# A change to a kernel

A Trainium2 kernel in Tile. Each change is traced through the code before it is run; then its result is given, and at the end why.

## The inputs

From the reference program:

~~~python
kernel_name = 'mk_prb_d2_jaxref_r4_b881b1'
~~~

The reference program's inputs, by name, type and shape:

~~~text
L0_attn_x: float32 [2, 2048, 256]
L0_attn_W_in: float32 [768, 256]
L0_attn_W_out: float32 [256, 256]
L0_attn_W_g1: float32 [128, 256]
L0_attn_W_g2: float32 [256, 128]
L0_attn_ln_w: float32 [256]
L0_ffn_weight: float32 [256, 256]
L0_ffn_bias: float32 [256]
L1_attn_Wq: float32 [256, 256]
L1_attn_bq: float32 [256]
L1_attn_Wk: float32 [256, 256]
L1_attn_bk: float32 [256]
L1_attn_Wv: float32 [256, 256]
L1_attn_bv: float32 [256]
L1_attn_Wf: float32 [256, 256]
L1_attn_bf: float32 [256]
L1_ffn_gate_W: float32 [8, 256]
L1_ffn_W_gate: float32 [8, 1024, 256]
L1_ffn_W_up: float32 [8, 1024, 256]
L1_ffn_W_down: float32 [8, 256, 1024]
~~~

## The kernel

This version passes the check below. Parts that the changes do not touch are left out, as marked.

~~~python
import math
from collections import deque
from contextlib import ExitStack
from functools import partial
from types import SimpleNamespace
import numpy as np
import concourse.bass as bass
import concourse.tile as tile
from concourse import bass_isa, mybir
from concourse._compat import with_exitstack
F32 = mybir.dt.float32
BF16 = mybir.dt.bfloat16
I32 = mybir.dt.int32
AF = mybir.ActivationFunctionType
ALU = mybir.AluOpType
AX = mybir.AxisListType
PSUM = bass.MemoryType.PSUM
P = 128
B, N, E = 2, 2048, 256
NT = B * N // P
TPB = N // P
ST = 512
NSTRIP = B * N // ST
HG = 2
# ... lines 25 to 27 left out
NG = H1 // 4
PLACES = (0, 1, 2, 3, 7, 6, 5, 4, 8, 11, 10, 9, 15, 12, 13, 14)
QT = 256
ORDERS = ((6, 7, 2, 3, 0, 1, 4, 5), (1, 0, 5, 4, 7, 6, 3, 2))
WIDE = 512
CENTER = N // 2
NEG_INF = -1.0e9
NE, FF = 8, 1024
NFC = FF // P
# ... lines 37 to 46 stand in the diff
GROWTH, TINY = 1e3, 1e-24
SPAN = 60.0
LIMIT = 16.0
SHIFT = 18.0
BEGIN = 32
LATE = 2
KR = HD + 4
VC = HD + 1
VW = H1 * VC + HR - VC
class InOrder:
    def __init__(self, tc, engine):
        self.tc, self.engine = tc, engine
    def __getattr__(self, name):
        begin = getattr(self.engine, name)
        return lambda *a, **k: self.tc.keep_in_program_order(begin(*a, **k))
class LayerNorm:
    def __init__(self, nc, pool, expo, name=""):
        self.nc, self.pool, self.expo, self.name = nc, pool, expo, name
        self.mv = self.tile("mv", [P, 4, 2])
    def tile(self, name, shape):
        name = f"ln_{name}{self.name}"
        return self.pool.tile(shape, F32, tag=name, name=name)
    def see(self, src, first, begin=lambda ins: ins):
# ... lines 70 to 92 left out
    for _ in mx_steps(nc, pool, src, v, mx_scales(nc, pool, src)):
        pass
    return v.rearrange("p (c e) -> p c e", e=E)
def mx_scales(nc, pool, src, begin=lambda ins: ins):
    nb = src.shape[1] * E // 32
    amax = pool.tile([P, nb], F32, tag="mx_amax", name="mx_amax")
    blocks = src.rearrange("p c e -> p (c e)").rearrange("p (b k) -> p b k", k=32)
    begin(nc.vector.tensor_reduce(amax, blocks, AX.X, ALU.max, apply_absolute_value=True))
# ... lines 101 to 107 left out
def mx_steps(nc, pool, src, v, scales, pin=lambda ins: ins, begin=lambda ins: ins):
    n = src.shape[1] * E
    nb = n // 32
    def blocks(t):
# ... lines 112 to 133 left out
    pin(nc.vector.scalar_tensor_tensor(nr, r, 0.125, nr, ALU.mult, ALU.add))
    nc.gpsimd.tensor_tensor(
        blocks(v), blocks(nr), nscale.unsqueeze(2).to_broadcast([P, nb, 32]), ALU.mult
    )
@with_exitstack
def two_layers(ctx: ExitStack, tc: tile.TileContext, a: dict, out: bass.AP):
    nc = tc.nc
    const = ctx.enter_context(tc.tile_pool(name="const", bufs=1))
    def load(name, shape, view=None, eng=None, dt=F32):
        t = const.tile(shape, dt, tag=name, name=name)
        (eng or nc.sync).dma_start(out=t, in_=view if view is not None else a[name])
        return t
    c = SimpleNamespace()
    c.ident = load("ident", [P, P])
    c.expo = const.tile([P, 4], F32, tag="expo", name="expo")
    nc.vector.memset(c.expo, -0.5)
    c.ones_row = const.tile([1, P], F32, tag="ones_row", name="ones_row")
    nc.vector.memset(c.ones_row, 1.0)
    c.ones_mat = const.tile([P, P], F32, tag="ones_mat", name="ones_mat")
    nc.vector.memset(c.ones_mat, 1.0)
# ... lines 154 to 161 stand in the diff
    c.normed = dram.tile([B * N, E], F32, tag="normed", name="normed")
    c.normed_v = c.normed.rearrange("(t p) e -> p t e", p=P)
    c.qk = dram.tile([2, 2, P, B * N], F32, tag="qk", name="qk")
# ... lines 165 to 183 stand in the diff
    la = keep.tile([P, NT, NE], F32, tag="la", name="la")
    norms = keep.tile([P, 1, NSTRIP], F32, tag="norms", name="norms")
    spans = keep.tile([P, NSTRIP, HG, 4, 2], F32, tag="spans", name="spans")
    operands = Operands(nc, keep, a, c)
    ready = Constants(nc, keep, a, c)
    fill = Fill(nc, keep, a, out, c)
    def besides(s):
        if s == 0:
            fill.begin()
            operands.make_first()
            ready.load()
        elif s < NSTRIP - 2:
            fill.rows(s - 1, NSTRIP - 3)
        elif s == NSTRIP - 2:
            operands.load_first()
    with tc.tile_pool(name="proj", bufs=1) as pool:
        layer0(tc, a, acc, spans, c, operands, Projections(tc, pool, a, c, norms, la), besides)
# ... lines 201 to 207 stand in the diff
    keep = ctx.enter_context(tc.tile_pool(name="gkeep", bufs=1))
    acc = keep.tile([P, NT, E], F32, tag="acc", name="acc")
    xn2T = keep.tile([P, 2, B * N], F32, tag="xn2T", name="xn2T")
    la = keep.tile([P, NT, NE], F32, tag="la", name="la")
    general_layer0(tc, a, acc, xn2T, la, c)
    later = ctx.enter_context(tc.tile_pool(name="glater", bufs=1))
    fill = Fill(nc, later, a, out, c)
    fill.begin()
    fill.rows(0, 1)
    routing = Routing(nc, nc.vector, later, a, c)
    routing.load()
    general_attention(tc, a, acc, xn2T, la, c, routing)
    for s in range(NSTRIP):
# ... lines 221 to 227 stand in the diff
        self.spare = pool.tile([P, RW], F32, tag="spare", name="spare")
    def begin(self):
        self.nc.sync.dma_start(out=self.spare, in_=self.a["spare"])
        self.nc.sync.dma_start(out=self.out[SPARE:, :], in_=self.spare[:, 0:E])
    def rows(self, part, parts):
        n = ROWS // P
        part = slice(part * n // parts, (part + 1) * n // parts)
        self.nc.sync.dma_start(
            out=self.c.table.rearrange("(n p) r -> p n r", p=P)[:, part, :],
            in_=self.spare.unsqueeze(1).to_broadcast([P, part.stop - part.start, RW]),
        )
class Constants:
    def __init__(self, nc, pool, a, c):
        self.nc, self.a, self.bf = nc, a, c.half_bias
        self.shift, self.mask, self.wf, self.bv, self.bvb, self.pi, self.grown = (
            pool.tile(shape, F32, tag=name, name=name)
            for name, shape in (
                ("shift", [P, 1]), ("keepmask", [P, 2, P]), ("cwf", [P, 2, E]), ("bv", [P, 2]),
                ("bvb", [P, 2, P]), ("pi", [P, NT, NE]), ("grown", [P, 1]),
            )
        )
    def load(self):
        nc, a = self.nc, self.a
        nc.vector.memset(self.shift, -SHIFT)
        nc.sync.dma_start(out=self.mask, in_=a["keepmask"])
        nc.sync.dma_start(out=self.wf, in_=a["cwf"].rearrange("(c p) o -> p c o", p=P))
        nc.sync.dma_start(out=self.bv, in_=a["bv"].rearrange("(c p) -> p c", p=P))
        nc.sync.dma_start(out=self.bf, in_=a["bf"].unsqueeze(0).to_broadcast([P, E]))
class Operands:
    def __init__(self, nc, pool, a, c):
        self.nc, self.a, self.c = nc, a, c
        self.heads, self.values = {}, {}
        self.pool = pool
        self.room = pool.tile([P, 2 * N], F32, tag="qk0", name="qk0")
        self.first_values = pool.tile([P, TPB, 7 * VC + HR], F32, tag="va0", name="va0")
    def make(self, pool, g):
# ... lines 264 to 268 left out
        for j, name in enumerate(("brows_q", "brows_k")):
            for h in range(4):
                at = h * HR + HD
# ... lines 272 to 274 left out
    def load(self, b, g):
        tokens = slice(b * N, (b + 1) * N)
        for h in range(4):
            row = (g * 4 + h) * HD
            for j in range(2):
                self.nc.sync.dma_start(
                    out=self.heads[g][h * HR : h * HR + HD, j, :],
                    in_=self.c.qk[j, row // P, row % P : row % P + HD, tokens],
                )
    def load_values(self, b, way, va):
        at = way * 8 * VC
# ... lines 286 to 300 left out
class Projections:
    def __init__(self, tc, pool, a, c, norms, la):
        self.tc, self.nc, self.c, self.norms, self.la = tc, tc.nc, c, norms, la
        self.pool, self.a = pool, a
        self.rows = pool.tile([P, 4, VW], F32, tag="v17", name="v17")
        self.nc.gpsimd.memset(self.rows, 0.0)
        self.nc.gpsimd.memset(self.by_head[:, :, :, HD : HD + 1], 1.0)
    def load(self):
        nc, pool, a = self.nc, self.pool, self.a
        def load(name, shape, view):
            t = pool.tile(shape, F32, tag=name, name=name)
            nc.sync.dma_start(out=t, in_=view)
            return t
        def columns(name):
            return load(name, [P, 2], a[name].rearrange("(g p) -> p g", p=P))
        self.w = [
            load(name, [P, 2, E], a[name].rearrange("(c p) o -> p c o", p=P))
            for name in ("cwq", "cwk")
        ]
        self.wv = load("wvg", [P, 2, E + NE], a["wvg"].rearrange("(c p) o -> p c o", p=P))
        self.bias = [columns("bq"), columns("bk")]
        self.own_f = load("own", [P, HR], a["own"])
    def prepare(self):
# ... lines 324 to 326 left out
        self.own = self.pool.tile([P, HR], BF16, tag="own_bf", name="own_bf")
# ... lines 328 to 354 left out
        ps = psum.tile([P, ST], F32, tag="mm", name="norm_ps")
# ... lines 356 to 379 left out
def layer0(ctx, tc, a, acc, spans, c, operands, projections, besides):
    nc = tc.nc
    ident, expo = c.ident, c.expo
    w = ctx.enter_context(tc.tile_pool(name="l0w", bufs=1))
    p1 = ctx.enter_context(tc.tile_pool(name="l0p1", bufs=1))
    p2 = ctx.enter_context(tc.tile_pool(name="l0p2", bufs=2))
# ... lines 386 to 398 left out
    def load(name, t, view, eng):
        if isinstance(t, list):
            t = w.tile(t, F32, tag=name, name=name)
        eng.dma_start(out=t, in_=view)
        return t
# ... lines 404 to 436 left out
    def tiles(t):
# ... lines 438 to 455 left out
    class Strip:
        def __init__(self, s):
            self.s = s
            self.ts = slice(4 * s, 4 * s + 4)
            self.x = acc[:, self.ts, :]
            self.first = s % (NSTRIP // B) == 0
            self.last = (s + 1) % (NSTRIP // B) == 0
            self.factors = {}
            self.early = s < 3
# ... lines 465 to 475 left out
        def values_gates(self):
# ... lines 477 to 479 left out
            for n in range(4):
# ... lines 481 to 493 left out
                if n % 2:
                    part = self.soft[:, n - 1 : n + 1, :]
# ... lines 496 to 553 left out
        def keys(self):
            self.kt = p2.tile([P, 4, E], F32, tag="kt", name="kt", bufs=1)
            for n2 in range(2):
# ... lines 557 to 562 left out
                part = self.kt[:, 2 * n2 : 2 * n2 + 2, :]
# ... lines 564 to 574 left out
        def gates_end(self):
            self.gate = p2.tile([P, 4, E], F32, tag="gate", name="gate", bufs=1)
            for n2 in range(2):
# ... lines 578 to 581 left out
                part = self.gate[:, 2 * n2 : 2 * n2 + 2, :]
# ... lines 583 to 631 left out
        def keep(self, n):
            nonlocal kept
            if not (self.last and n == 3):
                kept = p2.tile([P, HG, P], F32, tag="sum", name="kept")
                for h in range(HG):
                    nc.scalar.mul(kept[:, h, :], state[:, h, :], self.to_next(n)[:, h : h + 1])
# ... lines 638 to 684 left out
            self.onT = p2.tile([P, 2, ST], F32, tag="onT", name="onT", bufs=1)
# ... lines 686 to 741 left out
        after = strips[s + 1] if s + 1 < NSTRIP else None
        later = strips[s + 2] if s + 2 < NSTRIP else None
        before = strips[s - 1] if s else None
# ... lines 745 to 782 left out
        for _ in quantise:
# ... lines 784 to 812 left out
    ident, expo, ones_row, x_in, normed_v = c.ident, c.expo, c.ones_row, c.x_in, c.normed_v
    w = ctx.enter_context(tc.tile_pool(name="l0w", bufs=1))
    p1 = ctx.enter_context(tc.tile_pool(name="l0p1", bufs=1))
    p2 = ctx.enter_context(tc.tile_pool(name="l0p2", bufs=2))
# ... lines 817 to 821 left out
    def load(name, shape, view, eng, dt=F32):
        t = w.tile(shape, dt, tag=name, name=name)
        eng.dma_start(out=t, in_=view)
        return t
# ... lines 826 to 848 left out
        ps = ps_m.tile([P, 2, P], F32, tag="mm", name="wtr")
# ... lines 850 to 894 left out
        ps = ps_m.tile([P, ST], F32, tag="mm", name="g1_ps")
# ... lines 896 to 898 left out
        gate = p2.tile([P, 4, E], F32, tag="gate", name="gate", bufs=1)
# ... lines 900 to 916 left out
        def products(ql, kl, level):
            ps = ps_a.tile([P, HG * 4, P], F32, tag="a", name="a_ps")
            for hc in range(HG * 4):
                h, c = divmod(hc, 4)
                nc.tensor.matmul(
                    ps[:, hc, :], lhsT=kl[:, h, c * P : (c + 1) * P],
                    rhs=ql[:, h, c * P : (c + 1) * P], start=True, stop=True,
                )
            nc.vector.copy_predicated(
                attn, lvl[:, level : level + 1, :].to_broadcast([P, HG * 4, P]), ps
            )
# ... lines 928 to 990 left out
        onT = p2.tile([P, 2, ST], F32, tag="onT", name="onT", bufs=1)
# ... lines 992 to 1014 left out
        xT = xn2T[:, :, s * ST : (s + 1) * ST]
# ... lines 1016 to 1024 left out
class Sinkhorn:
    def __init__(self, nc, pool, psum, la, ones_mat):
        self.nc, self.pool, self.psum, self.la, self.ones_mat = nc, pool, psum, la, ones_mat
        self.done = 0
        self.csum = None
# ... lines 1030 to 1036 left out
    def rows(self):
        nc, pool, la, exp, take = self.nc, self.pool, self.la, self.exp, self.take
        if self.done == SINKHORN_ITERS:
            return
        first = self.done == 0
# ... lines 1042 to 1072 left out
def general_attention(ctx, tc, a, acc, xn2T, la, c, routing):
    nc = tc.nc
    ident, ones_row, ones_mat = c.ident, c.ones_row, c.ones_mat
    w = ctx.enter_context(tc.tile_pool(name="l1w", bufs=1))
    p2 = ctx.enter_context(tc.tile_pool(name="l1p2", bufs=2))
# ... lines 1078 to 1080 left out
    def load(name, shape, view, eng):
        t = w.tile(shape, F32, tag=name, name=name)
        eng.dma_start(out=t, in_=view)
        return t
# ... lines 1085 to 1178 left out
    def attend(g, qt, qa, ka, va):
# ... lines 1180 to 1218 left out
        o_sb = p2.tile([P, ST], F32, tag="o_sb", name="o_sb")
# ... lines 1220 to 1239 left out
    steps = [(b, g, qt) for b in range(B) for g in range(NG) for qt in range(N // ST)]
    operands = {}
# ... lines 1242 to 1248 left out
    for n, (b, g, qt) in enumerate(steps):
# ... lines 1250 to 1255 left out
        o_sb = attend(g, qt, *operands[b, g])
# ... lines 1257 to 1270 left out
    for _ in sends:
        pass
class DirectSinkhorn:
    def __init__(self, nc, vector, pool, psum, la, pi, grown, ones_mat):
        self.nc, self.vector = nc, vector
        self.pool, self.psum, self.ones_mat = pool, psum, ones_mat
        self.la, self.pi, self.grown = la, pi, grown
    def steps(self):
        nc, vector, pool, pi = self.nc, self.vector, self.pool, self.pi
        full = [P, NT, NE]
# ... lines 1281 to 1318 left out
        while n > 1:
            half = n // 2
# ... lines 1321 to 1326 left out
def _units():
    tiles = QT // P
# ... lines 1329 to 1341 left out
    rows = []
    for r in range(4):
        row = deque()
# ... lines 1345 to 1348 left out
    done, begun = [[None] * len(parts) for _ in range(4)], set()
    while any(rows):
        this = len(units)
        left, masks = [deque() for _ in range(4)], []
        for r, row in enumerate(rows):
            at = 0
            while row and at < WIDE:
# ... lines 1356 to 1358 left out
                first = (r, n) not in begun
# ... lines 1360 to 1368 left out
                if not found:
                    done[r][n] = this
                    row.popleft()
                left[r].append((r, *parts[n], kb, q0, q0 + now, at, first, not found))
                if diagonal is not None:
                    m0, m1 = max(diagonal, 0), min(diagonal + P, now)
                    if m0 < m1:
                        masks.append((r, parts[n][0][1], at + m0, m1 - m0, m0 - diagonal))
                at += now
        widths = [sum(piece[5] - piece[4] for piece in pieces) for pieces in left]
        taken, pieces = [0] * 4, []
        while any(left):
            r = min((r for r in range(4) if left[r]), key=lambda r: taken[r])
            piece = left[r].popleft()
            taken[r] += piece[5] - piece[4]
            pieces.append(piece)
        ended = [part for n, part in enumerate(parts)
                 if all(d[n] is not None for d in done) and max(d[n] for d in done) == this]
        units.append((pieces, widths, masks, ended))
# ... lines 1388 to 1394 stand in the diff
    p2 = ctx.enter_context(tc.tile_pool(name="ap2", bufs=2))
    ps_o = ctx.enter_context(tc.tile_pool(name="aps_o", bufs=1, space=PSUM))
    ps_m = ctx.enter_context(tc.tile_pool(name="aps_m", bufs=7, space=PSUM))
    ident = c.ident
    values = operands.values
    other_values = w.tile([P, TPB, 7 * VC + HR], F32, tag="va1", name="va1")
    shift, mask, wf, pi, grown = ready.shift, ready.mask, ready.wf, ready.pi, ready.grown
    for g in (2, 3):
        operands.make(w, g)
        operands.load(0, g)
    operands.load_values(0, 1, other_values)
    routing.load()
    def value_bias():
        vector.tensor_copy(ready.bvb, ready.bv.unsqueeze(2).to_broadcast([P, 2, P]))
        yield
        ps = ps_m.tile([P, E], F32, tag="mm", name="b_ps")
        for e in range(2):
            nc.tensor.matmul(
                ps, lhsT=ready.bvb[:, e, :], rhs=wf[:, e, :], start=e == 0, stop=e == 1
            )
        vector.tensor_tensor(c.half_bias, c.half_bias, ps, ALU.add)
# ... lines 1416 to 1421 left out
    def decide():
# ... lines 1423 to 1432 left out
        small = p2.tile([P, 1], F32, tag="small", name="small")
# ... lines 1434 to 1442 left out
        ps = ps_m.tile([1, P + 1], F32, tag="mm", name="d_ps")
# ... lines 1444 to 1447 left out
        row = p2.tile([1, P + 1], F32, tag="drow", name="drow")
# ... lines 1449 to 1461 left out
    attended, begun = {}, set()
    def normalise(b, way, qt, o_sb):
        half, i = qt // 2, qt % 2
        if (b, way, half) not in attended:
            attended[b, way, half] = p2.tile([P, 4, P], F32, tag="on", name="on")
        on = attended[b, way, half]
        ps = ps_m.tile([P, 4, P], F32, tag="mm", name="o_tr")
# ... lines 1469 to 1473 left out
        for n in range(2):
            at = (1 - n) * 64
# ... lines 1476 to 1481 left out
        if (b, way, half) not in begun:
# ... lines 1483 to 1485 left out
        ps = ps_m.tile([P, 4, P], F32, tag="mm", name="on_tr")
        for n in range(4):
            nc.tensor.transpose(ps[:, n, :], on[:, n, :], ident)
        onT = p2.tile([P, ST], F32, tag="onT", name="onT", bufs=1)
# ... lines 1490 to 1507 left out
        for r, (b, way, qt), group, kb, q0, q1, at, first, last in pieces:
# ... lines 1509 to 1520 left out
    def keep_only(pt, masks):
        for r, way, at, n, of in masks:
            part = pt[:, r, at : at + n]
            vector.tensor_tensor(part, part, mask[:, 1 - way, of : of + n], ALU.min)
    def weighted_sums(pieces, pt):
        for r, (b, way, qt), group, kb, q0, q1, at, first, last in pieces:
            h, to = group * 4 + r, (1 - group) * QT
# ... lines 1528 to 1534 left out
    chores, background, sends = deque(), router(), routing.sends(p2)
    waiting, copies = deque(), {}
    routed, unmasked = False, None
    def add_up():
        pieces, pt, ended = waiting.popleft()
        weighted_sums(pieces, pt)
        for step, group in ended:
            if step not in copies:
                copies[step] = p2.tile([P, 2 * QT], F32, tag="o_sb", name="o_sb")
            part = slice((1 - group) * QT, (2 - group) * QT)
            vector.tensor_copy(copies[step][:, part], o_ps[:, part])
            if group:
                chores.append(normalise(*step, copies.pop(step)))
                b, way, qt = step
                if qt == ORDERS[way][-1] and b + 1 < B:
                    operands.load_values(b + 1, way, values[b, way])
                    for g in range(2):
                        operands.load(b + 1, 2 * way + g)
    def do_chore():
        if chores and next(chores[0], True):
# ... lines 1555 to 1560 stand in the diff
            return operands.heads[2][:, n % 4, :]
        if name in ("hT", "wdown"):
            n = n % 2 + (2 if name == "wdown" else 0)
            if n not in larger:
                larger[n] = p2.tile([P, 4 * ST], F32, tag="pt", name="larger", bufs=4)
            return larger[n] if n >= 2 else larger[n].rearrange("p (f r) -> p f r", f=NFC)
        if name == "xT":
            t = operands.first_values.rearrange("p t d -> p (t d)")
            return t[:, n % 2 * ST : (n % 2 + 1) * ST].rearrange("p (e r) -> p e r", e=2)
        if name == "sg":
            if name not in larger:
                larger[name] = p2.tile([P, 4, BS], F32, tag="sk_beaten", name="sg", bufs=1)
            return larger[name][:, n % 4, :]
        if name == "y":
            t = other_values.rearrange("p t d -> p (t d)")
            return t[:, n % 4 * NC * E : (n % 4 + 1) * NC * E].rearrange("p (c d) -> p c d", c=NC)
        if name == "xb":
            return p2.tile(shape, dt, tag="rows", name="xb", bufs=3)
        if name.endswith("_ps"):
            pool, tag = (ps_o, "o") if name == "y_ps" else (ps_m, "mm")
# ... lines 1581 to 1587 stand in the diff
            next(bias)
        if n == len(units) - BEGIN:
            for left in (background, sends):
                for _ in left:
                    pass
            for block in ahead:
                block.load_rows()
                block.load_gate_up()
        pt = scores(pieces, widths)
# ... lines 1597 to 1599 left out
        before = len(chores)
        waiting.append((pieces, pt, ended))
# ... lines 1602 to 1612 left out
    while waiting:
# ... lines 1614 to 1616 left out
    for _ in experts.pieces(begun=True):
        for _ in range(2):
            do_chore()
class Routing:
    def __init__(self, nc, vector, pool, a, c):
        self.nc, self.vector, self.a, self.c = nc, vector, a, c
        self.constants = {
            name: pool.tile(shape, F32, tag=name, name=name)
            for name, shape in (
                ("tri", [P, P]), ("pidx", [P, 1]), ("bidx", [P, NBLK, NE]), ("eidx", [P, NE]),
                ("before", [P, NE * NE]), ("number", [P, NT, 1]),
            )
        }
        self.tri, self.pidx, self.bidx, self.eidx, self.before, self.number = (
            self.constants.values()
        )
        self.weights, self.first, self.second = (
            pool.tile([P, NT, NE], F32, tag=name, name=name)
            for name in ("weights", "first", "second")
        )
        self.over = pool.tile([1, 2], F32, tag="over", name="over")
        self.places = [
            pool.tile([P, NT], I32, tag=name, name=name) for name in ("place0", "place1")
        ]
    def load(self):
        for name, t in self.constants.items():
            self.nc.sync.dma_start(out=t, in_=self.a[name])
    def steps(self, pool, psum, pi):
        nc, vector = self.nc, self.vector
        first, second = self.first, self.second
        def tile_(name, shape, dt=F32, tag=None):
            return pool.tile(shape, dt, tag=tag or name, name=name, bufs=2 if tag == "sk_ex" else 1)
        shape = [P, NT, NE, NE]
        mine = pi.unsqueeze(3).to_broadcast(shape)
        other = pi.unsqueeze(2).to_broadcast(shape)
        beaten = tile_("sk_beaten", shape, BF16, "sk_beaten")
        equal = tile_("sk_equal", shape, BF16, "sk_equal")
# ... lines 1654 to 1669 left out
        part = tile_("sk_part", [P, NT, NE], tag="sk_part")
        for r, mark, to in ((0, first, self.weights), (1, second, part)):
# ... lines 1672 to 1684 left out
        upto = tile_("upto0", [P, NT, NE], tag="sk_ex")
        vector.tensor_copy(upto.rearrange("p t e -> p (t e)"), in_front[:, 1, :])
        place = tile_("place", [P, NT, NE], tag="sk_part")
        vector.tensor_tensor(
            place.rearrange("p t e -> p (t e)"), in_front[:, 0, :],
            upto.rearrange("p t e -> p (t e)"), ALU.subtract,
        )
        yield
        step = 1
        while step < NT:
            more = tile_(f"upto{step}", [P, NT, NE], tag="sk_ex")
            vector.tensor_copy(more[:, 0:step, :], upto[:, 0:step, :])
            vector.tensor_tensor(
                more[:, step:, :], upto[:, step:, :], upto[:, : NT - step, :], ALU.add
            )
            upto, step = more, 2 * step
            yield
        count = upto[:, NT - 1, :]
        number = tile_("number", [P, NE], I32)
# ... lines 1704 to 1714 stand in the diff
            more = tile_(f"end{step}", [P, 2, NE])
            vector.tensor_copy(more[:, :, 0:step], end[:, :, 0:step])
            vector.tensor_tensor(
                more[:, :, step:], end[:, :, step:], end[:, :, : NE - step], ALU.add
            )
            end = more
        yield
        start = tile_("start", [P, NE])
# ... lines 1723 to 1732 stand in the diff
        vector.tensor_tensor(place, place, upto, ALU.add)
        beyond = tile_("beyond", shape, tag="sk_equal")
        vector.tensor_tensor(
            beyond, place, in_full.unsqueeze(1).to_broadcast(shape), ALU.is_ge
        )
        vector.tensor_tensor(beyond, beyond, away.unsqueeze(1).to_broadcast(shape), ALU.mult)
        yield
        vector.tensor_tensor(place, place, start.unsqueeze(1).to_broadcast(shape), ALU.add)
        vector.tensor_tensor(place, place, beyond, ALU.add)
        yield
        for to, mark in zip(self.places, (first, second)):
            own = tile_("own", [P, NT, NE], tag="sk_beaten")
            vector.tensor_tensor(own, place, mark, ALU.mult)
            at = tile_("at", [P, NT], tag="sk_at")
            vector.tensor_reduce(at, own, AX.X, ALU.add)
            vector.tensor_scalar(to, at, float(ROWS - 1), None, ALU.min)
            yield
        ended = tile_("ended", [P, NBLK, NE], tag="sk_equal")
        for n, bs in enumerate((slice(0, NFULL), slice(NFULL, NBLK))):
            vector.tensor_tensor(
                ended[:, bs, :],
                end[:, n : n + 1, :].to_broadcast([P, bs.stop - bs.start, NE]),
                self.bidx[:, bs, :], ALU.is_le,
            )
        expert = tile_("expert", [P, NBLK])
        vector.tensor_reduce(expert, ended, AX.X, ALU.add)
# ... lines 1759 to 1772 stand in the diff
        vector.tensor_tensor(over[:, 0:1], over[:, 0:1], over[:, 1:2], ALU.max)
        vector.tensor_copy(self.c.more, over[:, 0:1])
    def fetch(self, pool, s):
        ts = slice(2 * s, 2 * s + 2)
        rows = pool.tile([P, 2, RW], F32, tag="rows", name="rows", bufs=3)
        self.nc.gpsimd.dma_start(out=rows[:, :, 0:E], in_=self.c.normed_v[:, ts, :])
        self.nc.gpsimd.tensor_copy(rows[:, :, E : E + NE], self.weights[:, ts, :])
        self.nc.gpsimd.tensor_copy(rows[:, :, E + NE :], self.number[:, ts, :])
        return rows
    def scatter(self, rows, s):
        for n in range(2):
            for to in self.places:
                self.nc.gpsimd.indirect_dma_start(
                    out=self.c.table, in_=rows[:, n, :], in_offset=None,
                    out_offset=bass.IndirectOffsetOnAxis(
                        ap=to[:, 2 * s + n : 2 * s + n + 1], axis=0
                    ),
                )
    def sends(self, pool):
        rows = self.fetch(pool, 0)
        for s in range(NT // 2):
            after = self.fetch(pool, s + 1) if s + 1 < NT // 2 else None
            self.scatter(rows, s)
            rows = after
            yield
# ... lines 1798 to 1806 stand in the diff
        e.nc.gpsimd.indirect_dma_start(
            out=w, out_offset=None, in_=e.a[name],
            in_offset=bass.IndirectOffsetOnAxis(
                ap=e.c.wrow[:, self.b : self.b + 1], axis=0
            ),
        )
        return w
    def load_gate_up(self):
        self.wgu = self.gather("wgateup").rearrange("p (j c f) -> p j c f", j=2, c=2)
    def load_down(self):
        self.wd = self.gather("wdown").rearrange("p (c d) -> p c d", c=NFC)
    def load_rows(self):
        self.xb = self.e.rooms("xb", self.n, [P, NC, RW])[:, 0 : self.tiles, :]
        load = self.e.nc.sync.dma_start(
            out=self.xb,
            in_=self.e.c.table[self.first : self.first + self.rows, :].rearrange(
# ... lines 1823 to 1825 left out
        self.e.tc.keep_in_program_order(load)
    def load(self):
        self.load_gate_up()
        self.load_down()
        self.load_rows()
    def open_rows(self):
        nc, rooms, n, xb, keep = (
            self.e.nc, self.e.rooms, self.tiles, self.xb, self.e.tc.keep_in_program_order
        )
        ps = rooms("x_ps", self.n, [P, 2 * BS]).rearrange("p (e r) -> p e r", e=2)
        for e in range(2):
            for c in range(n):
                keep(nc.tensor.transpose(
                    ps[:, e, c * P : (c + 1) * P], xb[:, c, e * P : (e + 1) * P], self.e.c.ident
                ))
        self.xT = rooms("xT", self.n, [P, 2, BS])
        nc.scalar.copy(self.xT[:, :, 0 : self.rows], ps[:, :, 0 : self.rows])
        by = rooms("by", self.n, [P, NC, NE])[:, 0:n, :]
        keep(nc.vector.tensor_tensor(
            by, xb[:, :, E : E + NE],
            self.e.c.mine[:, self.b : self.b + 1, :].to_broadcast([P, n, NE]), ALU.mult,
        ))
        self.wt = rooms("wt", self.n, [P, NC])
        nc.vector.tensor_reduce(self.wt[:, 0:n], by, AX.X, ALU.add)
        self.to = rooms("to", self.n, [P, NC], I32)
        keep(nc.vector.tensor_copy(self.to[:, 0:n], xb[:, :, E + NE]))
    def hidden(self):
        nc, rooms, rows = self.e.nc, self.e.rooms, slice(0, self.rows)
        self.hT = rooms("hT", self.n, [P, NFC, BS])
        for f in range(NFC):
# ... lines 1856 to 1862 left out
            sg = rooms("sg", f, [P, BS])[:, rows]
            nc.scalar.activation(sg, ps[:, 0, rows], AF.Silu)
            nc.vector.tensor_tensor(self.hT[:, f, rows], sg, ps[:, 1, rows], ALU.mult)
            if f % 2:
                yield
    def add_rows(self):
        nc, out = self.e.nc, self.e.out
        ps = self.e.rooms("y_ps", self.n, [P, NC * E]).rearrange("p (c d) -> p c d", c=NC)
        y = self.e.rooms("y", self.n, [P, NC, E])
        for c in range(self.tiles):
            for fc in range(NFC):
                nc.tensor.matmul(
                    ps[:, c, :], lhsT=self.hT[:, fc, c * P : (c + 1) * P], rhs=self.wd[:, fc, :],
                    start=fc == 0, stop=fc == NFC - 1,
                )
        for c in range(self.tiles):
            nc.vector.scalar_tensor_tensor(
                y[:, c, :], ps[:, c, :], self.wt[:, c : c + 1], self.e.c.half_bias,
                ALU.mult, ALU.add,
            )
            nc.gpsimd.indirect_dma_start(
# ... lines 1884 to 1897 stand in the diff
        for n, block in enumerate(todo):
            if n + 2 < len(todo):
                todo[n + 2].load()
            last = n + 1 == len(todo)
            for part, _ in enumerate(block.hidden()):
                if last and part == 0:
                    todo[n - 1].add_rows()
                yield
            if not last:
# ... lines 1907 to 1925 stand in the diff
    s, t = np.arange(P)[:, None], np.arange(P)[None, :]
    lvl = np.zeros((P, LEVELS + 1, P), np.int32)
    lvl[:, 0, :] = s == t
    for n in range(LEVELS):
        lvl[:, n + 1, :] = ((s >> (n + 1)) == (t >> (n + 1))) & ((s >> n) % 2 == 0) & ((t >> n) % 2 == 1)
    c["lvl"] = lvl
    mask = np.zeros((P, 2, P), f32)
# ... lines 1933 to 1935 left out
    c["keepmask"] = np.where(mask == 0, np.float32(3e38), np.float32(0))
    c["pos"] = np.stack([np.arange(N) - CENTER, np.ones(N)]).astype(f32)
    sel = np.zeros((P, P), f32)
# ... lines 1939 to 1941 left out
    to = ((s <= t) * 1 - (s <= 63)).astype(f32)
    c["sums"] = np.stack([-to, to - (s == t)], 1)
    c["sums"][:, 0, 63] = (s[:, 0] <= 63) * -1.0
    c["upto"] = (s <= t).astype(f32)
    own = np.zeros((P, HR), f32)
    own[np.arange(P), np.arange(P) // HD] = 1.0
    c["own"] = own
    c["tri"] = (s < t).astype(f32)
    c["pidx"] = np.arange(P, dtype=f32)[:, None]
# ... lines 1951 to 1957 stand in the diff
    return c
def _slopes():
    half = H1 // 2
    base = np.float32(24.0 ** (1.0 / half))
    return (np.float32(1.0) / base ** np.arange(1, half + 1, dtype=np.float32)).astype(np.float32)
def _bias_rows():
    slopes = _slopes()
    high = (slopes.view(np.int32) & np.int32(~0xFFF)).view(np.float32)
    low = slopes - high
    pos = (np.arange(N) - CENTER).astype(np.float32)
    q, k = np.ones((2, H1, 4, N), np.float32)
    for h in range(H1):
        sign = np.float32(1.0 if h < H1 // 2 else -1.0)
        for r, part in ((0, high[h % len(high)]), (2, low[h % len(low)])):
            q[h, r] = -sign * part * pos
            k[h, r + 1] = sign * part * pos
    return q, k
def _alibi_rows():
    half = H1 // 2
# ... lines 1977 to 1983 left out
        for r, part in ((0, high[h % half]), (2, low[h % half])):
# ... lines 1985 to 1996 left out
def kernel(**inputs):
# ... lines 1998 to 2008 left out
    arrays = {
# ... lines 2010 to 2037 left out
        "wgateup": np.concatenate(
            [_by_partition(i[f"L1_ffn_W_{name}"].transpose(0, 2, 1)) for name in ("gate", "up")],
            axis=1,
# ... lines 2041 to 2057 left out
~~~

## The check

Each version is built for the chip and then run in the instruction-level simulator with its race detector on. The run must end, and the outputs must be finite and agree with the reference within bounds. A version can fail by a data race, a semaphore race, a deadlock, NaN or inf, wrong values, a read of memory that it has not written, or a refusal by the build. The simulator fills memory that was never written with NaN and refuses most reads of bytes that still belong to an earlier tile. Tile gives a tile its slot at its first write; tiles of one tag take their slots in the order in which the code first writes them, while other ready work may be reordered; a deadlock over slots is found when the kernel is built.

## Change 1, to the kernel above

~~~diff
--- before.py
+++ after.py
@@ -37,10 +37,11 @@
 BS = 256
 NC = BS // P
 NFULL = (2 * B * N + NE * (BS // 2 - 1)) // BS
-NHALF = NE
-NBLK = NFULL + NHALF
-ROWS = NFULL * BS + NHALF * BS // 2
-FULLS, HALVES = 2 * B * N // BS, 5
+SB = 32
+NSMALL = 4 * NE
+NBLK = NFULL + NSMALL
+ROWS = NFULL * BS + NSMALL * SB
+FULLS, GROUPS = 2 * B * N // BS, 2
 SPARE = B * N
 RW = E + NE + 1
 SINKHORN_ITERS = 20
@@ -154,8 +155,10 @@
     c.special, c.more, c.general = (
         const.tile([1, 1], I32, tag=name, name=name) for name in ("special", "more", "general")
     )
-    c.mine = const.tile([P, NBLK, NE], F32, tag="mine", name="mine")
+    c.mine = const.tile([P, NFULL + NSMALL // 4, NE], F32, tag="mine", name="mine")
     c.wrow = const.tile([P, NBLK], I32, tag="wrow", name="wrow")
+    c.nowhere = const.tile([P, 4], I32, tag="nowhere", name="nowhere")
+    c.wpart = const.tile([P, 2, NSMALL], I32, tag="wpart", name="wpart")
     c.half_bias = const.tile([P, E], F32, tag="half_bias", name="half_bias")
     dram = ctx.enter_context(tc.tile_pool(name="dram", bufs=1, space=bass.MemoryType.DRAM))
     c.table = dram.tile([ROWS, RW], F32, tag="table", name="table")
@@ -165,19 +168,16 @@
     c.v = dram.tile([B * N, VW], F32, tag="v", name="v")
     c.x_in = a["x"].rearrange("b n e -> (b n) e").rearrange("(t p) e -> p t e", p=P)
     c.out_v = out[0 : B * N, :].rearrange("(t p) e -> p t e", p=P)
-    blocks = list(range(FULLS))
-    for i in range(HALVES):
-        blocks.insert(FULLS - 6 * i, NFULL + i)
-    usual_way(tc, a, out, c, blocks)
+    usual_way(tc, a, out, c)
     def where(flag):
         return tc.If(nc.values_load(flag[0:1, 0:1], min_val=0, max_val=1) > 0)
     with where(c.special):
         with where(c.more):
-            layer1_experts(tc, a, out, c, [b for b in range(NBLK) if b not in blocks])
+            layer1_experts(tc, a, out, c, range(FULLS, NFULL), range(GROUPS, NSMALL // 4))
         with where(c.general):
             general_way(tc, a, out, c)
 @with_exitstack
-def usual_way(ctx, tc, a, out, c, blocks):
+def usual_way(ctx, tc, a, out, c):
     nc = tc.nc
     keep = ctx.enter_context(tc.tile_pool(name="keep", bufs=1))
     acc = keep.tile([P, NT, E], F32, tag="acc", name="acc")
@@ -201,7 +201,7 @@
     later = ctx.enter_context(tc.tile_pool(name="later", bufs=1))
     vector = InOrder(tc, nc.vector)
     routing = Routing(nc, vector, later, a, c)
-    attention(tc, a, out, acc, la, norms, spans, c, operands, ready, routing, blocks, vector)
+    attention(tc, a, out, acc, la, norms, spans, c, operands, ready, routing, vector)
 @with_exitstack
 def general_way(ctx, tc, a, out, c):
     nc = tc.nc
@@ -221,7 +221,7 @@
         ts = slice(4 * s, 4 * s + 4)
         nc.sync.dma_start(out=c.out_v[:, ts, :], in_=acc[:, ts, :])
     nc.vector.memset(c.half_bias, 0.0)
-    layer1_experts(tc, a, out, c, range(NBLK))
+    layer1_experts(tc, a, out, c, range(NFULL), range(NSMALL // 4))
 class Fill:
     def __init__(self, nc, pool, a, out, c):
         self.nc, self.a, self.out, self.c = nc, a, out, c
@@ -1388,7 +1388,7 @@
     return units
 @with_exitstack
 def attention(
-    ctx, tc, a, out, acc, la, norms, spans, c, operands, ready, routing, blocks, vector
+    ctx, tc, a, out, acc, la, norms, spans, c, operands, ready, routing, vector
 ):
     nc = tc.nc
     w = ctx.enter_context(tc.tile_pool(name="aw", bufs=1))
@@ -1555,6 +1555,15 @@
             chores.popleft()
     larger = {}
     def rooms(name, n, shape, dt=F32):
+        if name == "group_w":
+            return acc.rearrange("p t e -> p (t e)").rearrange("p (r f) -> p r f", r=4)
+        if name in ("group_b", "group_x", "group_h", "group_y"):
+            tag = {"group_b": "on", "group_x": "on", "group_h": "o_sb", "group_y": "onT"}[name]
+            return p2.tile(
+                [P, ST], F32, tag=tag, name=name, bufs=1 if tag == "onT" else 2
+            )[:, 0 : shape[1]]
+        if name == "group_s":
+            return p2.tile(shape, F32, tag="sk_equal", name=name, bufs=1)
         if name == "wgateup":
             return operands.heads[(0, 1, 3)[n % 3]].rearrange("p j t -> p (j t)")
         if name == "wdown" and n % 4 < 2:
@@ -1581,7 +1590,7 @@
             return pool.tile([P, ST], F32, tag=tag, name=name)
         return p2.tile(shape, dt, tag=name, name=name, bufs=4)
     bias = value_bias()
-    experts = Experts(tc, a, out, c, rooms, blocks)
+    experts = Experts(tc, a, out, c, rooms, range(FULLS), range(GROUPS))
     ahead = experts.todo[0:2]
     for n, (pieces, widths, masks, ended) in enumerate(units):
         if n in (len(units) // 4 - 4, len(units) // 4):
@@ -1704,11 +1713,15 @@
         vector.tensor_scalar(number, count, float(BS // 2 - 1), None, ALU.add)
         vector.tensor_scalar(number, number, BS.bit_length() - 1, None, ALU.logical_shift_right)
         blocks = tile_("blocks", [P, 2, NE])
-        full, half = blocks[:, 0, :], blocks[:, 1, :]
+        full, small = blocks[:, 0, :], blocks[:, 1, :]
         vector.tensor_copy(full, number)
         in_full = tile_("in_full", [P, NE])
         vector.tensor_scalar(in_full, full, float(BS), None, ALU.mult)
-        vector.tensor_tensor(half, count, in_full, ALU.is_gt)
+        vector.tensor_tensor(small, count, in_full, ALU.is_gt)
+        for n in range(1, BS // 2 // SB):
+            one = tile_(f"small{n}", [P, NE])
+            vector.scalar_tensor_tensor(one, in_full, float(n * SB), count, ALU.add, ALU.is_lt)
+            vector.tensor_tensor(small, small, one, ALU.add)
         yield
         end = blocks
         for step in (1, 2, 4):
@@ -1723,10 +1736,12 @@
         vector.tensor_tensor(start, end[:, 0, :], full, ALU.subtract)
         vector.tensor_scalar(start, start, float(BS), None, ALU.mult)
         away = tile_("away", [P, NE])
-        vector.tensor_tensor(away, end[:, 1, :], half, ALU.subtract)
-        vector.scalar_tensor_tensor(away, end[:, 0, :], -2.0, away, ALU.mult, ALU.add)
+        vector.tensor_tensor(away, end[:, 1, :], small, ALU.subtract)
+        vector.scalar_tensor_tensor(
+            away, end[:, 0, :], -float(BS // SB), away, ALU.mult, ALU.add
+        )
         vector.tensor_scalar(
-            away, away, float(BS // 2), float(NFULL * BS), ALU.mult, ALU.add
+            away, away, float(SB), float(NFULL * BS), ALU.mult, ALU.add
         )
         yield
         shape = [P, NT, NE]
@@ -1759,14 +1774,35 @@
         vector.tensor_scalar(expert, expert, float(NE - 1), None, ALU.min)
         yield
         vector.tensor_tensor(
-            self.c.mine, self.eidx.unsqueeze(1).to_broadcast([P, NBLK, NE]),
-            expert.unsqueeze(2).to_broadcast([P, NBLK, NE]), ALU.is_equal,
+            self.c.mine[:, 0:NFULL, :], self.eidx.unsqueeze(1).to_broadcast([P, NFULL, NE]),
+            expert[:, 0:NFULL].unsqueeze(2).to_broadcast([P, NFULL, NE]), ALU.is_equal,
         )
+        groups = NSMALL // 4
+        by_group = expert[:, NFULL:].rearrange("p (g r) -> p g r", r=4)
+        for r in range(4):
+            rows = slice(r * SB, (r + 1) * SB)
+            vector.tensor_tensor(
+                self.c.mine[rows, NFULL:, :],
+                self.eidx[rows, :].unsqueeze(1).to_broadcast([SB, groups, NE]),
+                by_group[rows, :, r : r + 1].to_broadcast([SB, groups, NE]), ALU.is_equal,
+            )
+        yield
         row = tile_("row", [P, NBLK])
         vector.tensor_scalar(row, expert, float(P), self.pidx, ALU.mult, ALU.add)
         vector.tensor_copy(self.c.wrow, row)
+        nowhere = tile_("nowhere_f", [P, 4])
+        vector.tensor_scalar(
+            nowhere, self.pidx.to_broadcast([P, 4]), float(SPARE), None, ALU.add
+        )
+        vector.tensor_copy(self.c.nowhere, nowhere)
+        for n in range(2):
+            part = tile_(f"part{n}", [P, NSMALL])
+            vector.tensor_scalar(
+                part, row[:, NFULL:], 2.0, float(n), ALU.mult, ALU.add
+            )
+            vector.tensor_copy(self.c.wpart[:, n, :], part)
         over = self.over
-        for n, done in enumerate((FULLS, HALVES)):
+        for n, done in enumerate((FULLS, 4 * GROUPS)):
             vector.tensor_scalar(
                 over[:, n : n + 1], end[0:1, n, NE - 1 :], float(done), None, ALU.is_gt
             )
@@ -1798,9 +1834,7 @@
 class Block:
     def __init__(self, e, n, b):
         self.e, self.n, self.b = e, n, b
-        self.tiles = NC if b < NFULL else NC // 2
-        self.rows = self.tiles * P
-        self.first = b * BS if b < NFULL else NFULL * BS + (b - NFULL) * BS // 2
+        self.tiles, self.rows, self.first = NC, BS, b * BS
     def gather(self, name):
         e = self.e
         w = e.rooms(name, self.n, [P, e.a[name].shape[1]])
@@ -1884,14 +1918,118 @@
                 out=out, out_offset=bass.IndirectOffsetOnAxis(ap=self.to[:, c : c + 1], axis=0),
                 in_=y[:, c, :], in_offset=None, compute_op=ALU.add,
             )
+class Group:
+    def __init__(self, e, g):
+        self.e, self.g = e, g
+        self.b = NFULL + 4 * g
+        self.first = NFULL * BS + g * P
+        self.tiles = [slice(r * SB, (r + 1) * SB) for r in range(4)]
+    def gather(self, name, part):
+        e = self.e
+        rows, first = (e.c.wpart[:, part, :], NFULL) if name == "wgateup" else (e.c.wrow, 0)
+        self.w = e.rooms("group_w", 0, [P, 4, 2 * FF])
+        for r in range(4):
+            e.nc.gpsimd.indirect_dma_start(
+                out=self.w[:, r, :], out_offset=None,
+                in_=e.a[name].rearrange("r (j f) -> (r j) f", f=2 * FF),
+                in_offset=bass.IndirectOffsetOnAxis(
+                    ap=rows[:, self.b + r - first : self.b + r - first + 1], axis=0
+                ),
+            )
+    def load(self):
+        self.xb = self.e.rooms("group_b", 0, [P, RW])
+        load = self.e.nc.sync.dma_start(
+            out=self.xb, in_=self.e.c.table[self.first : self.first + P, :]
+        )
+        self.e.tc.keep_in_program_order(load)
+        self.gather("wgateup", 0)
+    def open_rows(self):
+        nc, rooms, xb, keep = self.e.nc, self.e.rooms, self.xb, self.e.tc.keep_in_program_order
+        ps = rooms("h_ps", 0, [P, 2 * BS])
+        for c in range(2):
+            keep(nc.tensor.transpose(
+                ps[:, c * P : (c + 1) * P], xb[:, c * P : (c + 1) * P], self.e.c.ident
+            ))
+        self.xT = rooms("group_x", 0, [P, 2 * P])
+        nc.scalar.copy(self.xT, ps[:, 0 : 2 * P])
+        by = rooms("group_by", 0, [P, NE])
+        keep(nc.vector.tensor_tensor(
+            by, xb[:, E : E + NE], self.e.c.mine[:, NFULL + self.g, :], ALU.mult
+        ))
+        self.wt = rooms("group_wt", 0, [P, 1])
+        nc.vector.tensor_reduce(self.wt, by, AX.X, ALU.add)
+        self.to = rooms("group_to", 0, [P, 4], I32)
+        keep(nc.vector.tensor_copy(self.to, self.e.c.nowhere))
+        for r, rows in enumerate(self.tiles):
+            keep(nc.vector.tensor_copy(self.to[rows, r : r + 1], xb[rows, E + NE :]))
+    def products(self, part):
+        for half in range(2):
+            ps = self.e.rooms("h_ps", half, [P, 2 * BS])
+            for c in range(2):
+                for r, rows in enumerate(self.tiles):
+                    at = c * FF + half * ST
+                    self.e.nc.tensor.matmul(
+                        ps[rows, :], lhsT=self.xT[:, c * P + r * SB : c * P + (r + 1) * SB],
+                        rhs=self.w[:, r, at : at + ST], start=c == 0, stop=c == 1,
+                    )
+            yield slice(half * ST, (half + 1) * ST), ps
+    def gate(self):
+        self.h = self.e.rooms("group_s", 0, [P, FF])
+        for part, ps in self.products(0):
+            self.e.nc.scalar.activation(self.h[:, part], ps, AF.Silu)
+        self.gather("wgateup", 1)
+    def up(self):
+        for part, ps in self.products(1):
+            self.e.nc.vector.tensor_tensor(self.h[:, part], self.h[:, part], ps, ALU.mult)
+        self.gather("wdown", 0)
+    def turn(self):
+        self.hT = []
+        for half in range(2):
+            ps = self.e.rooms("h_ps", half, [P, 2 * BS])
+            for n in range(4):
+                at = half * ST + n * P
+                self.e.tc.keep_in_program_order(self.e.nc.tensor.transpose(
+                    ps[:, n * P : (n + 1) * P], self.h[:, at : at + P], self.e.c.ident
+                ))
+            self.hT.append(self.e.rooms("group_h", half, [P, ST]))
+            self.e.nc.scalar.copy(self.hT[half], ps)
+    def down(self):
+        nc = self.e.nc
+        ps = self.e.rooms("h_ps", 0, [P, 2 * BS])[:, 0:E]
+        for fc in range(NFC):
+            for r, rows in enumerate(self.tiles):
+                at = fc % 4 * P + r * SB
+                nc.tensor.matmul(
+                    ps[rows, :], lhsT=self.hT[fc // 4][:, at : at + SB],
+                    rhs=self.w[:, r, fc * E : (fc + 1) * E], start=fc == 0, stop=fc == NFC - 1,
+                )
+        y = self.e.rooms("group_y", 0, [P, E])
+        nc.vector.scalar_tensor_tensor(
+            y, ps, self.wt, self.e.c.half_bias, ALU.mult, ALU.add
+        )
+        for r in range(4):
+            nc.gpsimd.indirect_dma_start(
+                out=self.e.out, out_offset=bass.IndirectOffsetOnAxis(ap=self.to[:, r : r + 1], axis=0),
+                in_=y, in_offset=None, compute_op=ALU.add,
+            )
+    def steps(self):
+        return ((0, self.load), (3, self.open_rows), (1, self.gate), (4, self.up), (1, self.turn),
+                (3, self.down))
 class Experts:
-    def __init__(self, tc, a, out, c, rooms, blocks):
+    def __init__(self, tc, a, out, c, rooms, blocks, groups):
         self.tc, self.nc, self.a, self.out, self.c = tc, tc.nc, a, out, c
         self.rooms = rooms
         self.todo = [Block(self, n, b) for n, b in enumerate(blocks)]
+        self.between = deque()
+        at = 3
+        for g in groups:
+            for behind, step in Group(self, g).steps():
+                at += behind
+                self.between.append((at, step))
+            at += 1
     def pieces(self, begun=False):
-        todo = self.todo
-        if not begun:
+        todo, between = self.todo, self.between
+        if todo and not begun:
             for block in todo[0:2]:
                 block.load()
             todo[0].open_rows()
@@ -1907,19 +2045,25 @@
                 todo[n + 1].open_rows()
             if n and not last:
                 todo[n - 1].add_rows()
+            while between and between[0][0] <= n and not last:
+                between.popleft()[1]()
             yield
-        todo[-1].add_rows()
-@with_exitstack
-def layer1_experts(ctx, tc, a, out, c, blocks):
-    p2 = ctx.enter_context(tc.tile_pool(name="moe", bufs=2))
-    psum = ctx.enter_context(tc.tile_pool(name="moeps", bufs=2, space=PSUM))
+        if todo:
+            todo[-1].add_rows()
+        for _, step in between:
+            step()
+def layer1_experts(tc, a, out, c, blocks, groups):
     bufs = {"wgateup": 3, "wdown": 4, "xb": 4, "y": 4, "by": 4, "wt": 4, "to": 4,
-            "h_ps": 4}
-    def rooms(name, n, shape, dt=F32):
-        pool = psum if name.endswith("_ps") else p2
-        return pool.tile(shape, dt, tag=name, name=name, bufs=bufs.get(name, 2))
-    for _ in Experts(tc, a, out, c, rooms, blocks).pieces():
-        pass
+            "h_ps": 4, "group_w": 1}
+    for kind in ((blocks, ()), ((), groups)):
+        with tc.tile_pool(name="moe", bufs=2) as p2, tc.tile_pool(
+            name="moeps", bufs=2, space=PSUM
+        ) as psum:
+            def rooms(name, n, shape, dt=F32):
+                pool = psum if name.endswith("_ps") else p2
+                return pool.tile(shape, dt, tag=name, name=name, bufs=bufs.get(name, 2))
+            for _ in Experts(tc, a, out, c, rooms, *kind).pieces():
+                pass
 def _constants():
     f32 = np.float32
     c = {"ident": np.eye(P, dtype=f32)}
@@ -1951,7 +2095,7 @@
     c["spare"] = np.zeros((P, RW), f32)
     c["spare"][:, E + NE] = SPARE + np.arange(P)
     c["number"] = (np.arange(NT)[None, :, None] * P + np.arange(P)[:, None, None]).astype(f32)
-    own = np.concatenate([np.arange(NFULL), np.arange(NHALF)])
+    own = np.concatenate([np.arange(NFULL), np.arange(NSMALL)])
     c["bidx"] = np.broadcast_to(own[None, :, None], (P, NBLK, NE)).astype(f32)
     c["eidx"] = np.broadcast_to(np.arange(NE)[None, :], (P, NE)).astype(f32)
     c["before"] = np.tile((np.arange(NE)[None, :] < np.arange(NE)[:, None]).reshape(1, -1), (P, 1)).astype(f32)
~~~

### Trace

1. The diff in order.
 - Constants: `SB = 32`, `NSMALL = 4 * NE`, new `NBLK`, `ROWS`, `FULLS, GROUPS`.
 - `mine` is resized; `wrow` grows; `nowhere` and `wpart` are new.
 - `attention`, the `more` branch and `general_way` pass ranges for blocks and groups; `usual_way` no longer takes `blocks`.
 - `rooms` puts `group_w` on `acc`, the others on tags `on`, `o_sb`, `onT`, `sk_equal`.
 - `Routing.steps` counts small blocks and writes `mine`, `wrow`, `nowhere`, `wpart`, `over`.
 - `Block` becomes full only; `Group` is new.
 - `Experts.pieces` interleaves group steps; `layer1_experts` opens two pool pairs in turn; `bidx` is extended.

2. Constants. `NFULL` = (8192 + 8·127)//256 = 35. `NSMALL` = 32, `NBLK` = 67. `ROWS` = 8960 + 1024 = 9984 = 78·128, the old value (8960 + 8·128), so `Fill.rows` still covers the table. `mine` has 35 + 8 = 43 blocks, as before.

3. Do the counts fit? `number` is (count+127)>>8, so the rest after full blocks is at most 128 rows. `small` is (count > in_full) plus three tests in_full+32n < count for n = 1, 2, 3. A rest of 1 gives 1, 33 gives 2, 128 gives 4, and a negative rest gives 0. Eight experts give at most 32.

4. Addresses. `away` = 32·(smallstart − 8·end0) + 8960, where `start` adds 256·(end0 − full). A row beyond `in_full` lands at place − 256·full + 8960 + 32·smallstart, which is right. `own` runs 0..34 and then 0..31, matching the two `ended` slices; a small block past the end is clamped to expert 7 and holds spare rows.

5. `mine[rows, NFULL:, :]` uses partitions 32r to 32r+31. Output, `eidx[rows, :]` and `by_group[rows, :, r : r + 1]` share the quadrant, so the Trainium skill's hazard for two SBUF inputs in different quadrants (VectorE page) does not arise. Shapes are [32, 8, 8] on all three. All 43 blocks and all partitions are written. `wpart` is 2·row + n, at most 2047, exact in fp32.

6. Gathers. `wgateup` has 4096 columns (`j=2, c=2, f`=1024). Viewed as `(r j) f` with f = 2048, row 2r+part is the gate or the up half. The index column is `self.b + r - first` = 4g + r: for g = 0 columns 0..3, for g = 7 columns 28..31 of 32. `wdown` has 2048 columns, so j = 1 and `wrow` column 35+4g+r is used, at most 66. `acc` is 8192 fp32 per partition, exactly [4, 2048].

7. Is `acc` dead when group 0 loads, and are weights overwritten while read? `at` starts at 3: load 3, open 6, gate 7, up 11, turn 12, down 15. Group 1: 16, 19, 20, 24, 25, 28. All are below 31, so `not last` never blocks them. Within a group the next gather is emitted after the matmuls that read the previous weights, and Tile orders overlapping views. Chores still run in that loop, two calls per yield; each block yields five times, so about 38 calls precede the load at the end of n = 3. Chore lengths are left out. Block 0's `add_rows` at n = 1 already accumulates into `out`, so the residual stores would have to be emitted by about then. That is supporting evidence, not a printed close.

8. Slots. Tag `on` has two: b0, x0, then b1 takes b0's slot, last read at n = 6, and x1 takes x0's, last read at n = 11. `o_sb`: two hT halves, last read at 15, wanted again at 25. `onT`: one y per group. `sk_equal`: `h` is 1024·4 = 4096 bytes, equal to the BF16 `sk_equal` of 2048 elements; last read at 12, rewritten at 20. The `mm` banks each end their use inside the same step, or by the adjacent half. Emission order is therefore itself a workable order, as long as chores have released their two `on` tiles by n = 3. No cycle is printed.

9. PSUM groups. `products` loops c outside r: at c = 0 four matmuls with `start` go to partitions 0, 32, 64, 96 of one bank. Could the second clear the first's bits? The Trainium skill (PSUM page) makes the zero region bank × written quadrants, and each writes exactly one quadrant of 32. Groups in separate quadrants are independent, so c = 1 accumulates correctly. The same holds in `down` over fc = 0..7. Different column tiles may share a bank; different row tiles of one tiling mode may not write one bank and quadrant at the same time, and here K = 128 throughout. Width 512 fp32 is one bank.

10. Layout of the arithmetic. `xT` columns are c·128 + token, matching the lhsT slice. The weights are at c·1024 + half·512. `h` is token by feature; `turn` puts feature chunk fc at `hT[fc // 4]`, columns (fc%4)·128 + token, which `down` slices by r. `up` has one PSUM input. `wt` is a [P, 1] scalar. Every byte read (xT, h, hT, y, 265 columns of xb, spare rows) is written first.

11. Scatter duplicates. `to` starts as SPARE + p; column r then gets the token ids of its 32 rows. A padded row at group row p holds SPARE + p, since 8960 = 70·128 keeps the table row modulo 128 equal to p. Within one DMA the ids belong to one expert and are unique, so the duplicate-index warning (DMA page) is met. The four DMAs repeat spare rows across each other; they all write `out`, and Tile orders tracked writes.

12. Overflow path. `over` tests more than 32 full or 8 small; `more` runs blocks 32..34 and groups 2..7, the exact remainder. With `()` blocks, `if todo and not begun` and `if todo` skip, and the tail loop runs every step in order. PSUM: blocks use 4 + 2 + 2 banks, groups 4. The first pools close before the second open.

13. Space in the usual way: `bidx` adds 768 bytes, `wpart` 256, and small scratch brings growth to about 2 KiB. The total cannot be formed, since many tiles are left out. Large group buffers reuse existing slots.

14. Weighing: no printed line fails. The remaining risks are the SBUF total and a late chore holding `on` or `acc`. The riskiest new access is the gather into `acc` at n = 3, which is closed as to order by Tile's tracking of `group_w` as a view of `acc`; the four-quadrant accumulation is closed by `start=c == 0` over `ps[rows, :]`. The forecast is a pass, with a build refusal or slot deadlock as the next likeliest outcomes.

Verdict before the run: it passes the check (chance of passing: 73 in 100).

### Result

The version passed the check. It also gave the right result on a Trainium2 chip.

## Why change 1 passed

A near version was refused by the build:

~~~text
AssertionError: indirect_dma_start: the indexed AP [[4096, 1024], [1, 2048]] (in_ when in_offset is given, out when out_offset is given) must be contiguous. The chip reads each indexed row at base + index * (product of the sizes after the offset axis) and ignores the AP's strides. Index a contiguous view instead, for example flatten the tensor and multiply the indices by the real row stride.
  line 1624, in attention: for _ in experts.pieces(begun=True):
  line 2023, in pieces: between.popleft()[1]()
  line 1921, in load: self.gather("wgateup", 0)
  line 1908, in gather: e.nc.gpsimd.indirect_dma_start(
~~~

From that version to this one (the hunks that bear on the fault; 5 others are left out):

~~~diff
--- before.py
+++ after.py
@@ -156,6 +156,8 @@
         const.tile([1, 1], I32, tag=name, name=name) for name in ("special", "more", "general")
     )
-    c.mine = const.tile([P, NBLK, NE], F32, tag="mine", name="mine")
+    c.mine = const.tile([P, NFULL + NSMALL // 4, NE], F32, tag="mine", name="mine")
     c.wrow = const.tile([P, NBLK], I32, tag="wrow", name="wrow")
+    c.nowhere = const.tile([P, 4], I32, tag="nowhere", name="nowhere")
+    c.wpart = const.tile([P, 2, NSMALL], I32, tag="wpart", name="wpart")
     c.half_bias = const.tile([P, E], F32, tag="half_bias", name="half_bias")
     dram = ctx.enter_context(tc.tile_pool(name="dram", bufs=1, space=bass.MemoryType.DRAM))
@@ -1773,10 +1775,31 @@
         yield
         vector.tensor_tensor(
-            self.c.mine, self.eidx.unsqueeze(1).to_broadcast([P, NBLK, NE]),
-            expert.unsqueeze(2).to_broadcast([P, NBLK, NE]), ALU.is_equal,
+            self.c.mine[:, 0:NFULL, :], self.eidx.unsqueeze(1).to_broadcast([P, NFULL, NE]),
+            expert[:, 0:NFULL].unsqueeze(2).to_broadcast([P, NFULL, NE]), ALU.is_equal,
         )
+        groups = NSMALL // 4
+        by_group = expert[:, NFULL:].rearrange("p (g r) -> p g r", r=4)
+        for r in range(4):
+            rows = slice(r * SB, (r + 1) * SB)
+            vector.tensor_tensor(
+                self.c.mine[rows, NFULL:, :],
+                self.eidx[rows, :].unsqueeze(1).to_broadcast([SB, groups, NE]),
+                by_group[rows, :, r : r + 1].to_broadcast([SB, groups, NE]), ALU.is_equal,
+            )
+        yield
         row = tile_("row", [P, NBLK])
         vector.tensor_scalar(row, expert, float(P), self.pidx, ALU.mult, ALU.add)
         vector.tensor_copy(self.c.wrow, row)
+        nowhere = tile_("nowhere_f", [P, 4])
+        vector.tensor_scalar(
+            nowhere, self.pidx.to_broadcast([P, 4]), float(SPARE), None, ALU.add
+        )
+        vector.tensor_copy(self.c.nowhere, nowhere)
+        for n in range(2):
+            part = tile_(f"part{n}", [P, NSMALL])
+            vector.tensor_scalar(
+                part, row[:, NFULL:], 2.0, float(n), ALU.mult, ALU.add
+            )
+            vector.tensor_copy(self.c.wpart[:, n, :], part)
         over = self.over
         for n, done in enumerate((FULLS, 4 * GROUPS)):
@@ -1904,11 +1927,12 @@
     def gather(self, name, part):
         e = self.e
+        rows, first = (e.c.wpart[:, part, :], NFULL) if name == "wgateup" else (e.c.wrow, 0)
         self.w = e.rooms("group_w", 0, [P, 4, 2 * FF])
         for r in range(4):
             e.nc.gpsimd.indirect_dma_start(
                 out=self.w[:, r, :], out_offset=None,
-                in_=e.a[name][:, part * 2 * FF : (part + 1) * 2 * FF],
+                in_=e.a[name].rearrange("r (j f) -> (r j) f", f=2 * FF),
                 in_offset=bass.IndirectOffsetOnAxis(
-                    ap=e.c.wrow[:, self.b + r : self.b + r + 1], axis=0
+                    ap=rows[:, self.b + r - first : self.b + r - first + 1], axis=0
                 ),
             )
~~~

The easiest place to break was the half-width weight gather. `group_w` takes 2048 fp32 per expert, while a row of `wgateup` has 4096, so each gather must fetch half a row. The near version sliced: `in_=e.a[name][:, part * 2 * FF : (part + 1) * 2 * FF]`, indexed by `e.c.wrow`. That access pattern is the printed `[[4096, 1024], [1, 2048]]`: rows 4096 apart, 2048 long. The message states the rule: the indexed pattern must be contiguous, because the chip reads each row at base + index * (product of the sizes after the offset axis) and ignores the strides. Index i would therefore step 2048 elements, not 4096.

This version indexes `e.a[name].rearrange("r (j f) -> (r j) f", f=2 * FF)`, which is contiguous, and `wpart` holds `row[:, NFULL:]` times 2.0 plus `float(n)`. Row 2r + part is then exactly the wanted half. For `wdown`, 2048 wide, the same view leaves r unchanged and `wrow` still serves.

The rule comes from the message. The near build stopped at the first group's `self.gather("wgateup", 0)`, so its later differences were not run.

The trace in hindsight. Step 6 decided it: it recomputed row 2r+part, columns 0..3 and 28..31 of 32, and at most 66 for `wdown`. All recount. It did not name contiguity as a condition, so the build rule was met without being weighed.

Step 1 is false in "the others on tags `on`, `o_sb`, `onT`, `sk_equal`": `group_by`, `group_wt` and `group_to` match none of those branches and fall through to tags of their own with `bufs=4`. Its "`mine` is resized" is also false: the expression changes, but 35 + 8 is the 43 blocks that the old `NBLK` gave, as step 2 says.

Steps 7 and 8 rested on left-out chore lengths, and step 13 on a total that could not be formed. The result settles these for the checked build: `acc` and the `on` slots serve, and the space suffices.

To carry over. When an indirect DMA is changed to fetch part of a row, check that the indexed access pattern is contiguous; a column slice is not, so a flattened view needs its indices multiplied to match.
